# A change to a kernel

A Trainium2 kernel in raw Bass. Each change is traced through the code before it is run; then its result is given, and at the end why.

## The inputs

The reference program's inputs, by name, type and shape:

~~~text
x: float32 [4, 1024, 256]
ctx_1024: float32 [4, 77, 256]
L0_attn_in_proj_w: float32 [768, 256]
L0_attn_in_proj_b: float32 [768]
L0_attn_out_proj_w: float32 [256, 256]
L0_attn_out_proj_b: float32 [256]
L0_xattn_ln_gamma: float32 [256]
L0_xattn_ln_beta: float32 [256]
L0_xattn_w_q: float32 [256, 1024]
L0_xattn_w_kv: float32 [256, 2048]
L0_xattn_w_out: float32 [1024, 256]
L0_xattn_b_out: float32 [256]
L0_xattn_gate: float32 [1]
L0_ffn_w_gate: float32 [768, 256]
L0_ffn_w_up: float32 [768, 256]
L0_ffn_w_down: float32 [256, 768]
L1_attn_decay: float32 [16]
L1_attn_Wq: float32 [256, 256]
L1_attn_Wv: float32 [256, 256]
L1_attn_Wg: float32 [256, 256]
L1_attn_Wo: float32 [256, 256]
L1_attn_ln_gamma: float32 [256]
L1_attn_ln_beta: float32 [256]
L1_ffn_w_gate: float32 [704, 256]
L1_ffn_w_up: float32 [704, 256]
L1_ffn_w_down: float32 [256, 704]
~~~

## The kernel

This version passes the check below. Parts that the changes do not touch are left out, as marked.

~~~python
from contextlib import ExitStack, contextmanager
import concourse.bass as bass
from concourse import mybir
F32 = mybir.dt.float32
BF16 = mybir.dt.bfloat16
I32 = mybir.dt.int32
ALU = mybir.AluOpType
ACT = mybir.ActivationFunctionType
AX = mybir.AxisListType
RMAX = bass.bass_isa.ReduceOp.max
P = 128
B, S, D = 4, 1024, 256
# ... lines 13 to 15 left out
TB = S // P
NEG = -1.0e30
BIG = 1.0e30
# ... lines 19 to 26 left out
KV = 77
HX, HDX = 16, 64
# ... lines 29 to 40 left out
class Steps:
    def __init__(self, engine, sem, per=0, turn=0):
        self.engine, self.sem, self.per, self.base, self.k = engine, sem, per, turn * per, 0
    def then(self, ins):
        self.did(ins)
        self.after()
    def did(self, ins):
        self.k += 1
        ins.then_inc(self.sem, 1)
# ... lines 50 to 59 left out
PIECES = ([(0, (0, 1, 2, 3), 0, 128, 128), (1, (0, 1), 0, 256, 256), (1, (2, 3), 0, 256, 256)]
# ... lines 61 to 65 left out
DIAG = [k for k, (c, j) in enumerate(PV_STEPS) if j >= 4 * c]
# ... lines 67 to 100 left out
              + [("v", 0, i) for i in range(4)] + [("qk", 0, n, half) for n in (2, 3) for half in range(2)] + [("maxima", 0)])
LAST_JOBS = ([("at", B - 1, c, 0) for c in range(CH)] + [("outputs", GROUPS - 1, 1)] + [("at", B - 1, c, 1) for c in range(CH)]
             + [("y", B - 1, i) for i in range(4)])
JOBS = FIRST_JOBS + [j for G in range(GROUPS) for j in [job_at(G, k) for k in range(NS)] if j] + LAST_JOBS
JOB_NO = {job: n for n, job in enumerate(JOBS)}
LAST_BANKS = dict(zip(LAST_JOBS, (0, 1, 7, 2, 3, 4, 5, 0, 1)))
def job_bank(job):
    if job in LAST_BANKS:
        return LAST_BANKS[job]
    return 7 - JOB_NO[job] % 4 if JOB_NO[job] < len(FIRST_JOBS) else 7
def kept_by_act(n):
    return sum(job[0] in ("x", "v", "at") for job in JOBS[:n])
def kept_by_dve(n):
    return n - kept_by_act(n)
def stage_constants(nc, env, A):
    with ExitStack() as ctx:
        sem = ctx.enter_context(semaphores(nc))
        sb = lambda n, s, d=F32: ctx.enter_context(nc.sbuf_tensor(n, s, d))
        in_loaded, out_loaded, bias_loaded, made, turned, kept, ordered = (sem(n) for n in (
            "c_in_loaded", "c_out_loaded", "c_bias_loaded", "c_made", "c_turned", "c_kept", "c_ordered"))
        bias = sb("bias", [6, P])
        bias_dh = sb("bias_dh", [6, P])
        w_in = sb("w_in", [P, 6, D])
        w_out = sb("w_out", [P, 2, D])
        with nc.Block() as block:
            @block.sync
            def _(sp):
                sp.dma_start(w_in[:], A["L0_attn_in_proj_w"].rearrange("(m p) c -> p m c", p=P)).then_inc(in_loaded, 16)
                sp.dma_start(w_out[:], A["L0_attn_out_proj_w"].rearrange("(m p) c -> p m c", p=P)).then_inc(out_loaded, 16)
                sp.dma_start(env.X[:, 0:TB, :], A["x"][0].rearrange("(t p) c -> p t c", p=P)).then_inc(env.x_loaded[0], 16)
                sp.dma_start(env.b_out[:], A["L0_attn_out_proj_b"].partition_broadcast(P)).then_inc(env.b_out_loaded, 16)
                for b in range(1, B):
                    sp.dma_start(env.X[:, TB * b:TB * b + TB, :], A["x"][b].rearrange("(t p) c -> p t c", p=P)).then_inc(env.x_loaded[b], 16)
            @block.scalar
            def _(act):
                act.dma_start(bias[:], A["L0_attn_in_proj_b"].rearrange("(m p) -> m p", p=P)).then_inc(bias_loaded, 16)
            @block.gpsimd
            def _(pool):
                step = Steps(pool, made)
# ... lines 140 to 147 stand in the diff
                step.then(pool.memset(env.zero[:], 0.0))
            @block.tensor
            def _(pe):
                pe.wait_ge(made, 7)
                pe.wait_ge(in_loaded, 16)
                for c in range(CH):
                    for m in range(6):
                        mm = pe.transpose(env.ps[:, c * 1024 + m * P:c * 1024 + (m + 1) * P], w_in[:, m, c * P:(c + 1) * P], env.ident[:])
                    mm.then_inc(turned, 1)
                pe.wait_ge(ordered, 1)
                for k, rows in enumerate((bias_dh, bias)):
                    mm = pe.transpose(env.banks[:, 4, 8 * k:8 * k + 6], rows[:], env.ident[0:6, 0:6])
                mm.then_inc(turned, 1)
                pe.wait_ge(out_loaded, 16)
                for c in range(CH):
                    for m in range(2):
                        mm = pe.transpose(env.banks[:, 5 + c, m * P:(m + 1) * P], w_out[:, m, c * P:(c + 1) * P], env.ident[:])
                    mm.then_inc(turned, 1)
            @block.vector
            def _(dve):
                dve.wait_ge(made, 7)
                dve.tensor_copy(env.identb[:], env.ident[:]).then_inc(kept, 1)
                dve.wait_ge(bias_loaded, 16)
                dve.tensor_copy(bias_dh[:].rearrange("m (f d h) -> m f d h", f=2, d=HD0),
                                bias[:].rearrange("m (f h d) -> m f d h", f=2, h=GH)).then_inc(ordered, 1)
                for c in range(CH):
                    dve.wait_ge(turned, c + 1)
                    qk = env.ps[:, c * 1024:c * 1024 + 2 * D]
                    dve.tensor_copy(env.w_inT[:, c, 0:2 * D].rearrange("p (f d h) -> p f d h", f=8, d=HD0),
                                    qk.rearrange("p (f h d) -> p f d h", f=8, h=GH)).then_inc(kept, 1)
                    dve.tensor_copy(env.w_inT[:, c, 2 * D:3 * D], env.ps[:, c * 1024 + 2 * D:c * 1024 + 3 * D]).then_inc(kept, 1)
                dve.wait_ge(turned, CH + 1)
                dve.tensor_copy(env.b_in[:, 0:4], env.banks[:, 4, 0:4]).then_inc(kept, 1)
                dve.tensor_copy(env.b_in[:, 4:6], env.banks[:, 4, 12:14]).then_inc(kept, 1)
                for c in range(CH):
                    dve.wait_ge(turned, CH + 1 + c + 1)
                    dve.tensor_copy(env.w_outT[:, c, :], env.banks[:, 5 + c, 0:D]).then_inc(kept, 1)
                dve.wait_ge(kept, 1 + 2 * CH + 2 + CH)
def stage_self_attention(nc, env, A):
    with ExitStack() as ctx:
        sem = ctx.enter_context(semaphores(nc))
        sb = lambda n, s, d=F32: ctx.enter_context(nc.sbuf_tensor(n, s, d))
        Qs = sb("Qs", [P, NG, GH, S], BF16)
        Ks = env.XT[:].rearrange("p c n -> p (c n)").bitcast(BF16).rearrange("p (g h n) -> p g h n", g=NG, h=GH)
        V = sb("V", [P, 2, TB, H0, 32])
        PT = sb("PT", [P, 3, GH, 512])
        part = [sb(f"part{k}", [P, 2, S], BF16) for k in range(3)]
        rest = sb("rest", [P, 2, 512])
        xT = sb("xT", [P, CH, S])
        aT = xT
# ... lines 198 to 203 stand in the diff
        st = sb("st", [P, 2, 6])
        mv = sb("mv", [P, TB, 2])
        var = sb("var", [P, TB])
        rstd = sb("rstd", [P, TB])
        shift = sb("shift", [P, TB])
        banks = env.banks
        psO = banks[:, 6, :]
        parts_d = env.parts_d
        x_loaded = env.x_loaded
        ones_set = sem("a_ones_set")
        more_ones = sem("a_more_ones")
        job_done = sem("a_job_done")
        act_kept = sem("a_act_kept")
        dve_kept = sem("a_dve_kept")
        high_split = sem("a_high_split")
        rest_split = sem("a_rest_split")
        parts_out = [[sem(f"a_parts_out{n}_{half}") for half in range(2)] for n in range(4)]
        stacked = [sem(f"a_stacked{g}") for g in range(NG)]
        s_done = sem("a_s_done")
        s_maxed = sem("a_s_maxed")
        nm_split = sem("a_nm_split")
        nm_loaded = sem("a_nm_loaded")
        t_done = sem("a_t_done")
        exp_done = sem("a_exp_done")
        pv_done = sem("a_pv_done")
        o_kept = sem("a_o_kept")
        o_done = sem("a_o_done")
        res_kept = sem("a_res_kept")
        var_done = sem("a_var_done")
        rstd_done = sem("a_rstd_done")
        x_done = sem("a_x_done")
        dstep = sem("a_dstep")
        pstep = sem("a_pstep")
        masked = sem("a_masked")
        ORDER = (0, 2, 1, 3)
        HM_RUNS = ((0, 0, 0, 1, 3), (0, 3, 1, 1, 2), (1, 3, 0, 2, 1), (1, 5, 0, 1, 1))
        L_RUNS = ((0, 5, 2, 1, 1), (1, 0, 0, 3, 1))
        LOADS = sum(times for *_, times in HM_RUNS + L_RUNS)
        def scores_at(G, k, h):
            return banks[:, 3 + (GH * (NS * G + k) + h) % 3, :]
        def piece_at(G, i):
            return banks[:, (NP * G + i) % 3, :]
        with nc.Block() as block:
            @block.sync
            def _(sp):
# ... lines 249 to 289 left out
                with nc.allow_non_contiguous_dma(reason="a column per partition"):
                    for k, name in enumerate(("L0_xattn_ln_gamma", "L0_xattn_ln_beta")):
# ... lines 292 to 298 left out
            def _(pool):
                step = Steps(pool, pstep)
                def take_bias(b):
# ... lines 302 to 305 left out
                    pool.tensor_tensor(env.X[:, TB * b:TB * b + TB, :], env.X[:, TB * b:TB * b + TB, :],
                                       env.b_out[:].unsqueeze(1).broadcast_to((P, TB, D)), ALU.add).then_inc(res_kept, 1)
                def split_rest(b, n, half):
# ... lines 309 to 311 left out
                    pool.tensor_tensor(part[2][:, n % 2, cols], rest[:, half, :], part[1][:, n % 2, cols], ALU.subtract).then_inc(rest_split, 1)
                def roots(b):
# ... lines 314 to 316 left out
                    step.then(pool.tensor_tensor(var[:], mv[:, :, 1], env.eps[:, 0:TB], ALU.add))
# ... lines 318 to 334 left out
                def mask(G, k):
                    K = NS * G + k
                    pool.wait_ge(exp_done, GH * K + GH)
                    pool.affine_select(out=PT[:, K % 3, :, 0:P], in_=PT[:, K % 3, :, 0:P], compare_op=ALU.is_ge, fill=0.0, base=0,
# ... lines 339 to 353 left out
            def _(act):
# ... lines 355 to 393 left out
                def normal(b, t):
                    if t == 0:
                        act.wait_ge(rstd_done, b + 1)
                    act.activation(env.X[:, TB * b + t, :], env.X[:, TB * b + t, :], ACT.Identity, scale=rstd[:, t:t + 1],
                                   bias=shift[:, t:t + 1]).then_inc(x_done, 1)
                def place_maxima(G):
                    act.wait_ge(dve_kept, kept_by_dve(JOB_NO[("maxima", G)] + 1))
                    for s in range(3):
                        act.dma_start(Qs[ROWS + s:ROWS + s + 1, G % NG, :, :].rearrange("o h (t q) -> o (h t) q", q=P),
                                      nmT[GH * TB * s:GH * TB * (s + 1), :]).then_inc(nm_loaded, 16)
                for job in FIRST_JOBS:
                    keep(job)
                place_maxima(0)
                for G in range(GROUPS):
                    for k in range(NS):
                        if k == 9 and G < GROUPS - 1:
                            place_maxima(G + 1)
                        for h in range(GH):
                            exponent(G, k, h)
                            if h == 2:
                                keep(job_at(G, k))
                        if G % NG == 1 and G > NG and k >= 4:
                            normal(G // NG - 1, k - 4)
                for job in LAST_JOBS:
                    keep(job)
                for t in range(TB):
                    normal(B - 1, t)
            @block.vector
            def _(dve):
                step = Steps(dve, dstep)
                def split_middle(b, n, half):
                    m = ORDER[n]
                    use = 8 * b + 2 * n + half
                    dve.wait_ge(high_split, use + 1)
                    if use >= 2:
                        dve.wait_ge(rest_split, use - 1)
                    dve.scalar_tensor_tensor(rest[:, half, :], banks[:, job_bank(("qk", b, n, half)), :], env.b_in[:, m:m + 1],
                                             part[0][:, n % 2, 512 * half:512 * half + 512], ALU.add, ALU.subtract).then_inc(dve_kept, 1)
                def maxima(G, i):
                    t, heads, k0, k1, stride = PIECES[i]
# ... lines 434 to 446 stand in the diff
                    step.then(dve.tensor_tensor(nm[:, 0, :, 4:TB], nm[:, 0, :, 4:TB], nm[:, 1, :, 4:TB], ALU.min))
                    step.then(dve.tensor_copy(nmp[:, 0, :], whole))
                    step.then(dve.tensor_tensor(whole, whole, nmp[:, 0, :], ALU.subtract))
                    step.then(dve.tensor_copy(nmp[:, 1, :], whole))
                    dve.tensor_tensor(nmp[:, 2, :], whole, nmp[:, 1, :], ALU.subtract).then_inc(nm_split, 1)
                def keep_maxima(G):
                    dve.wait_ge(job_done, JOB_NO[("maxima", G)] + 1)
                    if G > 0:
                        dve.wait_ge(nm_loaded, 48 * G)
                    dve.tensor_copy(nmT[:], banks[:, job_bank(("maxima", G)), :].bitcast(BF16)[0:3 * GH * TB, 0:P]).then_inc(dve_kept, 1)
                def keep_outputs(G, c):
                    dve.wait_ge(pv_done, NS * G + (4 if c == 0 else NS))
                    dve.tensor_copy(OT[:], psO).then_inc(o_kept, 1)
                def normalise(G, c):
                    job = ("outputs", G, c)
                    dve.wait_ge(job_done, JOB_NO[job] + 1)
                    g = G % NG
                    o = banks[:, job_bank(job), :].rearrange("p (t h d) -> p t h d", t=4, h=GH)
                    step.then(dve.reciprocal(rec[:], o[:, :, :, HD0]))
                    out = at[:, 4 * c:4 * c + 4, g * 64:g * 64 + 64].rearrange("p t (h d) -> p t h d", h=GH)
                    dve.tensor_tensor(out, o[:, :, :, 0:HD0], rec[:].unsqueeze(3).broadcast_to((P, 4, GH, HD0)),
                                      ALU.mult).then_inc(dve_kept, 1)
                def add_output(b, i):
                    dve.wait_ge(job_done, JOB_NO[("y", b, i)] + 1)
                    if i == 0:
                        dve.wait_ge(res_kept, b + 1)
                    X = env.X[:, TB * b + 2 * i:TB * b + 2 * i + 2, :]
                    dve.tensor_tensor(X, banks[:, job_bank(("y", b, i)), :].rearrange("p (t n) -> p t n", t=2), X, ALU.add).then_inc(dve_kept, 1)
                def output_stats(b, i):
                    dve.wait_ge(dve_kept, kept_by_dve(JOB_NO[("y", b, i)] + 1))
                    if i == 0 and b > 0:
                        dve.wait_ge(rstd_done, b)
                    step.did(dve.bn_stats(st[:, 0, :], env.X[:, TB * b + 2 * i, :]))
                    step.then(dve.bn_stats(st[:, 1, :], env.X[:, TB * b + 2 * i + 1, :]))
                    dve.nop(nofuse=True)
                    step.did(dve.bn_aggr(mv[:, 2 * i, :], st[:, 0, :]))
                    ins = dve.bn_aggr(mv[:, 2 * i + 1, :], st[:, 1, :])
                    if i < 3:
                        step.then(ins)
                    else:
                        step.after()
                        ins.then_inc(var_done, 1)
# ... lines 489 to 528 left out
            def _(pe):
                def turn_x(b, c, half):
# ... lines 531 to 533 left out
                    for q in range(4):
                        mm = pe.transpose(o[:, q * P:(q + 1) * P], env.X[:, TB * b + 4 * half + q, c * P:(c + 1) * P], env.ident[:])
# ... lines 536 to 550 left out
                def turn_maxima(G):
                    pe.wait_ge(nm_split, G + 1)
                    pe.transpose(banks[:, job_bank(("maxima", G)), :].bitcast(BF16)[0:3 * GH * TB, 0:P], nmp[:].rearrange("p s n -> p (s n)"),
                                 env.identb[:]).then_inc(job_done, 1)
                def turn_outputs(G, c):
                    pe.wait_ge(o_kept, 2 * G + c + 1)
                    o = banks[:, job_bank(("outputs", G, c)), :]
                    for q in range(4):
                        mm = pe.transpose(o[:, q * P:(q + 1) * P], OT[:, q * P:(q + 1) * P], env.ident[:])
                    mm.then_inc(job_done, 1)
                def turn_at(b, c, half):
                    o = banks[:, job_bank(("at", b, c, half)), :]
                    for q in range(4):
                        mm = pe.transpose(o[:, q * P:(q + 1) * P], at[:, 4 * half + q, c * P:(c + 1) * P], env.ident[:])
                    mm.then_inc(job_done, 1)
                def project_out(b, i):
                    o = banks[:, job_bank(("y", b, i)), :]
                    for a in range(2):
                        t = 2 * i + a
                        for c in range(CH):
                            mm = pe.matmul(o[:, a * D:(a + 1) * D], aT[:, c, t * P:(t + 1) * P], env.w_outT[:, c, :], start=c == 0, stop=c == CH - 1)
                    mm.then_inc(job_done, 1)
                def begin(job):
                    if job[0] == "x":
                        turn_x(*job[1:])
                    if job[0] == "qk":
                        project_qk(*job[1:])
                    if job[0] == "v":
                        project_v(*job[1:])
                    if job[0] == "maxima":
                        turn_maxima(*job[1:])
                    if job[0] == "outputs":
                        turn_outputs(*job[1:])
                    if job[0] == "at":
                        turn_at(*job[1:])
                    if job[0] == "y":
                        project_out(*job[1:])
                def all_kept_before(n):
                    pe.wait_ge(act_kept, kept_by_act(n))
                    pe.wait_ge(dve_kept, kept_by_dve(n))
                def piece(G, i):
                    t, heads, k0, k1, stride = PIECES[i]
                    if i == 0:
                        pe.wait_ge(stacked[G % NG], 16 * LOADS * (G // NG + 1))
# ... lines 595 to 607 stand in the diff
                    q0, q1 = max(512 * c, P * j), 512 * (c + 1)
                    n = GH * (NS * G + k) + h
                    if k == 0 and h == 0:
                        pe.wait_ge(nm_loaded, 48 * (G + 1))
                    if n >= 3:
                        pe.wait_ge(exp_done, n - 2)
                    o = scores_at(G, k, h)
                    mm = pe.matmul(o[:, 0:q1 - q0], Ks[0:ROWSM, G % NG, h, j * P:(j + 1) * P], Qs[0:ROWSM, G % NG, h, q0:q1], start=True, stop=True)
                    mm.then_inc(t_done, 1)
                def weigh(G, k):
                    c, j = PV_STEPS[k]
                    q0, q1 = max(512 * c, P * j), 512 * (c + 1)
                    K = NS * G + k
                    if j >= 4 * c:
                        pe.wait_ge(masked, masked_to(G, k))
                    else:
                        pe.wait_ge(exp_done, GH * K + GH)
                    if j == 0 and 2 * G + c > 0:
                        pe.wait_ge(o_kept, 2 * G + c)
                    for h in range(GH):
                        mm = pe.matmul(psO[32 * h:32 * h + 32, q0 - 512 * c:512], V[:, (G // NG) % 2, j, GH * (G % NG) + h, :],
                                       PT[:, K % 3, h, 0:q1 - q0], start=j == 0, stop=j == 4 * c + 3, skip_group_check=True)
                    mm.then_inc(pv_done, 1)
                for n, job in enumerate(FIRST_JOBS[:-1]):
                    if job == ("qk", 0, 0, 0):
                        pe.wait_ge(act_kept, kept_by_act(n))
                    elif n >= 4:
                        pe.wait_ge(act_kept, kept_by_act(n - 3))
                        if kept_by_dve(n - 3) > 0:
                            pe.wait_ge(dve_kept, kept_by_dve(n - 3))
                    begin(job)
                for i in range(NP):
                    piece(0, i)
                for i in range(3):
                    piece(1, i)
                all_kept_before(len(FIRST_JOBS) - 1)
                turn_maxima(0)
                for i in range(3, AHEAD):
# ... lines 646 to 698 left out
def stage_cross_weights(nc, env, A):
    with ExitStack() as ctx:
        sem = ctx.enter_context(semaphores(nc))
        sb = lambda n, s, d=F32: ctx.enter_context(nc.sbuf_tensor(n, s, d))
        CK = B * KV
# ... lines 704 to 717 left out
        first = {kind: min(n for n, j in enumerate(JOBS) if j[0] == kind) for kind in ("kv", "g", "vw")}
# ... lines 719 to 725 left out
        with nc.Block() as block:
            @block.sync
            def _(sp):
# ... lines 729 to 732 left out
                for n, (kind, at) in enumerate(JOBS):
# ... lines 734 to 739 left out
            def keep(engine, copy, parity):
                for n, (kind, at) in enumerate(JOBS):
# ... lines 742 to 745 left out
                    if kind == "ctx":
                        ins = copy(cT[:, at, :], o[:, 0:CK], 1.0)
                    elif kind == "wq":
                        ins = copy(wqT[:, at:at + 2, :], o.rearrange("p (m n) -> p m n", m=2), 1.0)
                    elif kind == "kv":
                        ins = copy(kvT[:, at, :], o[:, 0:CK], 1.0)
                    elif kind == "g":
                        h, c = at
                        ins = copy(env.G[:, :, c, h * KV:(h + 1) * KV], o[:, 0:CK].rearrange("p (b k) -> p b k", b=B), HDX ** -0.5)
                    else:
# ... lines 756 to 760 left out
                        ins = copy(vws[:, k % 4, :, :], o[0:KV, :].rearrange("p (b n) -> p b n", b=2), tanh_gate[0:KV, :])
                    ins.then_inc(kept[parity], 1)
# ... lines 763 to 775 left out
            def _(pe):
                pe.wait_ge(raw.loaded, 112)
                for n, (kind, at) in enumerate(JOBS):
# ... lines 779 to 821 left out
def stage_cross_attention(nc, env, A):
    with ExitStack() as ctx:
        sem = ctx.enter_context(semaphores(nc))
        sb = lambda n, s, d=F32: ctx.enter_context(nc.sbuf_tensor(n, s, d))
# ... lines 826 to 853 left out
        with nc.Block() as block:
# ... lines 855 to 858 left out
            def _(dve):
                dve.memset(Pr[:, :, HK:HK + 1], 1.0).then_inc(ones, 1)
                def statistics1(n, u):
                    dve.wait_ge(stat1, n)
                    dve.bn_stats(st[:], env.X[:, tile(n), :]).then_inc(dve_step, 1)
# ... lines 864 to 866 left out
                def inner(n, u):
# ... lines 868 to 870 left out
                    dve.tensor_scalar(xn[:, u:u + 1, :], env.X[:, tile(n), :], mv[:, u, 0, 0:1], rstd[:, u, 0:1],
                                      ALU.subtract, ALU.mult).then_inc(xn_done, 1)
                def maxima(n, u, k):
# ... lines 874 to 878 left out
                    dve.tensor_reduce(nmx[:, u, h0:h1], a, AX.X, ALU.max, negate=True).then_inc(maxed, 1)
# ... lines 880 to 896 left out
                def add(n, u):
# ... lines 898 to 900 left out
                    dve.tensor_tensor(r[:, u:u + 1, :], psY[:, 0:D].unsqueeze(1), env.X[:, tile(n), :], ALU.add).then_inc(added, 1)
# ... lines 902 to 907 left out
                def finish(n, u):
# ... lines 909 to 912 left out
                    dve.tensor_scalar(xo[:, u, :], r[:, u, :], mv[:, u, 1, 0:1], rstd[:, u, 1:2], ALU.subtract, ALU.mult).then_inc(fin, 1)
                    dve.wait_ge(fin, n + 1)
                    dve.tensor_reduce(env.amax[:, tile(n)], xo[:, u, :], AX.X, ALU.max, apply_absolute_value=True).then_inc(biggest, 1)
# ... lines 916 to 925 left out
                def step(n, u):
# ... lines 927 to 931 left out
                    if after_start(n, 1):
                        add(n - 1, v)
# ... lines 934 to 951 left out
                add(NT - 1, 1)
# ... lines 953 to 955 left out
            def _(pool):
                def root(n, u, which, stat, out):
                    pool.wait_ge(stat, n + 1)
                    pool.tensor_tensor(var[:, u, which:which + 1], mv[:, u, which, 1:2], env.eps[:, 0:1], ALU.add).then_inc(vared[which], 1)
# ... lines 960 to 965 left out
                def store(n, u):
                    pool.wait_ge(fin, n + 1)
                    pool.tensor_copy(env.X[:, tile(n), :], xo[:, u:u + 1, :]).then_inc(stored, 1)
# ... lines 969 to 979 left out
            def _(act):
                def exps(n, u):
                    for k, (h0, h1) in enumerate(BANK_HEADS):
# ... lines 983 to 988 left out
                        for h in range(h0, h1):
                            ins = act.activation(Pr[:, u, h * KV:(h + 1) * KV], psS[:, u, k, (h - h0) * KV:(h - h0 + 1) * KV], ACT.Exp,
                                                 bias=nmx[:, u, h:h + 1], accum_out=tot[:, u, h:h + 1])
                        ins.then_inc(exped, 1)
                def keep_inner(n, u):
# ... lines 994 to 996 left out
                    for c in range(CH):
                        ins = act.activation(xnT[:, u, c, :], psM[:, c * P:(c + 1) * P], ACT.Identity,
                                             scale=env.x_gb[:, 0, c:c + 1], bias=env.x_gb[:, 1, c:c + 1])
                    ins.then_inc(xn_kept, 1)
# ... lines 1001 to 1090 left out
class Tail:
    def __init__(self, nc, ctx, sem, env, name, slots, psX, scale=None, turned=True, shifts=False, room=None):
        sb = lambda n, s, d=F32: ctx.enter_context(nc.sbuf_tensor(name + n, s, d))
        self.env, self.psX, self.scale, self.slots, self.is_turned = env, psX, scale, slots, turned
# ... lines 1095 to 1105 left out
    def add(self, dve, n, u, y, apart=False):
        r = self.r[:, u:u + 1, :]
        x = self.env.X[:, bass.ds(self.place(n), 1), :]
        y = y.unsqueeze(1)
        if self.scale is None:
            ins = dve.tensor_tensor(r, y, x, ALU.add)
        else:
            ins = dve.scalar_tensor_tensor(out=r, in0=y, scalar=self.scale, in1=x, op0=ALU.mult, op1=ALU.add)
        ins.then_inc(self.added, 1)
# ... lines 1115 to 1124 left out
    def root(self, pool, n, u):
        pool.wait_ge(self.stat, n + 1)
        pool.tensor_tensor(self.var[:, u:u + 1], self.mv[:, u, 1:2], self.env.eps[:, 0:1], ALU.add).then_inc(self.vared, 1)
        pool.wait_ge(self.vared, n + 1)
        pool.tensor_tensor(self.rstd[:, u:u + 1], self.var[:, u:u + 1], self.env.mhalf[:, 0:1], ALU.pow).then_inc(self.rooted, 1)
    def finish(self, dve, n, u, reused=True, to=None):
# ... lines 1131 to 1136 left out
        dve.tensor_scalar(x, r, self.mv[:, u, 0:1], self.rstd[:, u:u + 1],
                          ALU.subtract, ALU.mult).then_inc(self.fin, 1)
    def root_and_shift(self, pool, n, u):
# ... lines 1140 to 1143 left out
        pool.tensor_tensor(self.shift[:, u:u + 1], self.env.zero[:, 0:1], self.shift[:, u:u + 1], ALU.subtract).then_inc(self.shifted, 1)
    def finish_scaled(self, act, n, u, x, r):
        act.wait_ge(self.shifted, 2 * n + 2)
        act.activation(x, r, ACT.Identity, scale=self.rstd[:, u:u + 1], bias=self.shift[:, u:u + 1]).then_inc(self.fin, 1)
    def store(self, pool, n, u):
        pool.wait_ge(self.fin, n + 1)
        pool.tensor_copy(self.env.X[:, bass.ds(n, 1), :], self.xo[:, u:u + 1, :]).then_inc(self.stored, 1)
# ... lines 1151 to 1166 left out
def stage_scale(nc, env, name, amax, unit, scale, factor):
    with ExitStack() as ctx:
        sem = ctx.enter_context(semaphores(nc, name))
        sb = lambda n, s, d=F32: ctx.enter_context(nc.sbuf_tensor(name + n, s, d))
# ... lines 1171 to 1174 left out
        with nc.Block() as block:
            @block.vector
            def _(dve):
                step = Steps(dve, chain)
                dve.tensor_reduce(most[:], amax, AX.XY, ALU.max).then_inc(reduced, 1)
                dve.wait_ge(turned, 1)
                step.then(dve.tensor_reduce(row[:], ROW, AX.X, ALU.max))
# ... lines 1182 to 1199 left out
class Ffn0Weights:
    def __init__(self, nc, ctx, env):
# ... lines 1202 to 1204 left out
        self.scale, self.inv = (ctx.enter_context(nc.sbuf_tensor("f_" + n, [P, 3 * self.nb], F32)) for n in ("scale", "inv"))
# ... lines 1206 to 1214 left out
    def quantise(self, dve, n):
# ... lines 1216 to 1223 left out
        def done(ins):
            self.steps += 1
            ins.then_inc(self.quantised, 1)
        if part == 0:
# ... lines 1228 to 1231 left out
            done(dve.tensor_reduce(s, b, AX.X, ALU.max, apply_absolute_value=True))
# ... lines 1233 to 1239 left out
        elif part == 2:
            dve.wait_ge(self.quantised, self.steps)
            done(dve.tensor_scalar(w, w, MAGIC, MAGIC, ALU.add, ALU.subtract))
# ... lines 1243 to 1245 left out
def stage_ffn0_weights(nc, env, unit_x, scale_x):
    with ExitStack() as ctx:
        sem = ctx.enter_context(semaphores(nc, "fw_"))
        sb = lambda n, s, d=F32: ctx.enter_context(nc.sbuf_tensor("fw_" + n, s, d))
# ... lines 1250 to 1258 left out
        with nc.Block() as block:
            @block.vector
            def _(dve):
                dve.tensor_reduce(most[:], env.amax[:], AX.X, ALU.max).then_inc(reduced, 1)
# ... lines 1263 to 1281 left out
            def _(pe):
                for n, (src, m, c) in enumerate(turns):
# ... lines 1284 to 1288 left out
def stage_ffn0(nc, env, A):
    with ExitStack() as ctx:
        sem = ctx.enter_context(semaphores(nc, "f0_"))
        sb = lambda n, s, d=F32: ctx.enter_context(nc.sbuf_tensor(n, s, d))
        env.wguT, env.wdT = sb("wguT", [P, CH, 2, F0]), sb("wdT", [P, M0, D])
# ... lines 1294 to 1321 left out
        with ExitStack() as inner, nc.Block() as block:
# ... lines 1323 to 1326 left out
            def _(dve):
                dve.memset(magic[:], MAGIC)
                step = Steps(dve, x_int)
                for b in range(NBLK):
                    x = env.XT[:, :, BLK * b:BLK * (b + 1)]
                    step.then(dve.tensor_scalar(x, x, f_x, MAGIC, ALU.mult, ALU.add))
                    step.then(dve.tensor_scalar(x, x, MAGIC, None, ALU.subtract))
                for b in range(NBLK):
                    for m in range(M0):
                        dve.wait_ge(g_kept, M0 * b + m + 1)
                        dve.tensor_reduce(most_h[:, b, m:m + 1], block_of(b)[:, m, :], AX.X, ALU.max,
# ... lines 1338 to 1340 left out
                dve.tensor_reduce(most_g, most_h[:].rearrange("p b m -> p (b m)"), AX.X, ALU.max).then_inc(g_reduced, 1)
                dve.wait_ge(g_turned, 1)
                step = Steps(dve, g_chain)
                step.then(dve.tensor_reduce(row[0:1, :], ROW[0:1, :], AX.X, ALU.max))
# ... lines 1345 to 1352 left out
                def sig_to_int(j):
                    dve.wait_ge(g_scaled, j + 1)
                    dve.tensor_scalar(unit_of(j), unit_of(j), MAGIC, None, ALU.subtract).then_inc(g_int, 1)
                def largest(j):
                    dve.wait_ge(prod, j + 1)
                    dve.tensor_reduce(most_s[:, j:j + 1], unit_of(j), AX.XY, ALU.max, apply_absolute_value=True).then_inc(h_maxed, 1)
                def limit(j):
                    dve.wait_ge(sig_scaled, j + 1)
                    dve.tensor_scalar(SG[:, j % 2, :, :], SG[:, j % 2, :, :], MAGIC, 65535.0, ALU.subtract, ALU.min).then_inc(sig_int, 1)
                sig_to_int(0)
                for j in range(UNITS):
# ... lines 1364 to 1367 left out
                    for i in range(M0 // 2):
                        m = M0 // 2 * (j % 2) + i
                        dve.wait_ge(u_done, M0 // 2 * j + i + 1)
                        dve.tensor_reduce(most_u[:, j // 2, m:m + 1], ps[:, m, :], AX.X, ALU.max, apply_absolute_value=True).then_inc(u_maxed, 1)
# ... lines 1372 to 1376 left out
                dve.tensor_reduce(most_us[:, 0:1], most_u[:].rearrange("p b m -> p (b m)"), AX.X, ALU.max).then_inc(us_reduced, 1)
# ... lines 1378 to 1381 left out
                dve.tensor_reduce(most_us[:, 1:2], most_s[:], AX.X, ALU.max).then_inc(us_reduced, 1)
                dve.wait_ge(us_turned, 1)
                step = Steps(dve, us_chain)
                step.then(dve.tensor_reduce(row[:], ROW, AX.X, ALU.max))
# ... lines 1386 to 1391 left out
                def prod_to_int(b):
                    dve.wait_ge(h_step, PAIRS * (b + 1))
                    dve.tensor_scalar(block_of(b), block_of(b), MAGIC, None, ALU.subtract).then_inc(h_int, 1)
                prod_to_int(0)
                for b in range(NBLK):
                    dve.wait_ge(h_int, b + 1)
                    for i in range(PAIRS):
                        dve.wait_ge(v_int, M0 * b + 2 * i + 2)
                        Hi = block_of(b)[:, 2 * i:2 * i + 2, :]
                        dve.scalar_tensor_tensor(out=Hi, in0=U[:, 2 * i:2 * i + 2, :], scalar=-MAGIC, in1=Hi, op0=ALU.add, op1=ALU.mult).then_inc(hu, 1)
                    if b + 1 < NBLK:
                        prod_to_int(b + 1)
                    for i in range(PAIRS):
                        dve.wait_ge(hu, PAIRS * b + i + 1)
                        dve.tensor_reduce(most_h[:, b, i:i + 1], block_of(b)[:, 2 * i:2 * i + 2, :], AX.XY, ALU.max,
# ... lines 1407 to 1485 left out
        with ExitStack() as inner:
            OQ = env.room[:, 0:2 * M0 * P].rearrange("p (u m q) -> p u m q", u=2, m=M0)
            tail = Tail(nc, inner, sem, env, "f0", 2, ps[:, 2, :], scale=s_o, room=env.room[:, 2 * M0 * P:2 * M0 * P + 4 * D])
            with nc.Block() as block:
# ... lines 1490 to 1493 left out
                def _(dve):
                    def to_int(n, u):
                        dve.wait_ge(o_step, n + 1)
                        dve.tensor_scalar(OQ[:, u, :, :], OQ[:, u, :, :], MAGIC, None, ALU.subtract).then_inc(o_int, 1)
                    to_int(0, 0)
                    def step(n, u):
# ... lines 1500 to 1504 left out
                        tail.add(dve, n, u, ps[:, u, 0:D])
# ... lines 1506 to 1569 left out
class RetentionRaw:
# ... lines 1571 to 1575 left out
    def load(self, nc, sp, A):
        for k, name in enumerate(("Wv", "Wq", "Wg", "Wo")):
            sp.dma_start(self.W[:, :, k, :], A["L1_attn_" + name].rearrange("(m p) c -> p m c", p=P)).then_inc(self.loaded, 16)
        with nc.allow_non_contiguous_dma(reason="a column per partition"):
            for k, name in enumerate(("L1_attn_ln_gamma", "L1_attn_ln_beta")):
                sp.dma_start(self.gb[:, k, :], A[name].rearrange("(c p) -> p c", p=P)).then_inc(self.loaded, 16)
            heads = A["L1_attn_decay"]
            for h in range(16):
                sp.dma_start(self.lam[16 * (h % 8):16 * (h % 8) + 16, h // 8:h // 8 + 1],
                             heads[h:h + 1].partition_broadcast(16)).then_inc(self.loaded, 16)
def stage_retention(nc, env, A):
    with ExitStack() as ctx:
        sem = ctx.enter_context(semaphores(nc, "r_"))
        sb = lambda n, s, d=F32: ctx.enter_context(nc.sbuf_tensor("r_" + n, s, d))
# ... lines 1590 to 1643 left out
        with nc.Block() as block:
# ... lines 1645 to 1672 left out
            def _(dve):
                def scan(n, half):
                    for m in range(CH):
# ... lines 1676 to 1680 left out
                        dve.tensor_tensor_scan(state[:, m, :], lam[:, m:m + 1].broadcast_to((P, BLK)), ps[:, m, :], initial,
                                               ALU.mult, ALU.add).then_inc(scanned, 1)
# ... lines 1683 to 1686 left out
                def inner(n):
# ... lines 1688 to 1698 left out
                    for t in range(4):
                        dve.tensor_scalar(z[:, t, :], ps[:, 6 + t // 2, (t % 2) * D:(t % 2) * D + D], mv[:, t, 0:1], rstd[:, t:t + 1],
                                          ALU.subtract, ALU.mult).then_inc(z_done, 1)
# ... lines 1702 to 1705 left out
                def refine(g):
# ... lines 1707 to 1717 left out
                    dve.scalar_tensor_tensor(out=roots, in0=rough_inv, scalar=3.0, in1=roots, op0=ALU.add, op1=ALU.mult).then_inc(measured, 1)
                def split_context(half):
# ... lines 1720 to 1724 left out
                    step.then(dve.tensor_tensor(small, rows, parts[:, :, 0, :], ALU.subtract))
                    step.then(dve.tensor_copy(parts[:, :, 1, :], small))
                    step.then(dve.tensor_tensor(parts[:, :, 2, :], small, parts[:, :, 1, :], ALU.subtract))
                scan(0, 0)
                def step(n, half, last):
# ... lines 1730 to 1736 left out
                    for t in range(6):
                        if t < 4:
                            dve.wait_ge(o_done, 4 * n + t + 1)
                            tail.add(dve, 4 * n + t, t, ps[:, 6 + t // 2, (t % 2) * D:(t % 2) * D + D], apart=True)
# ... lines 1741 to 1756 left out
            def _(pool):
                def step(n, half, last):
                    pool.wait_ge(stats, 4 * n + 4)
                    pool.tensor_tensor(var[:], mv[:, :, 1], env.eps[:, 0:4], ALU.add).then_inc(vared, 1)
# ... lines 1761 to 1766 left out
                pool.memset(env.costs[:], BIG).then_inc(env.costs_set, 1)
# ... lines 1768 to 1775 left out
            def _(act):
# ... lines 1777 to 1805 left out
                for b in range(B):
                    act.activation(sq[0:KV, 0, 0:D], context[:, b, :], ACT.Square, accum_out=aa[:, b:b + 1]).then_inc(squared, 1)
# ... lines 1808 to 1911 left out
class Ffn1Weights:
    def __init__(self, nc, ctx, sem, env):
        sb = lambda n, s, d=F32: ctx.enter_context(nc.sbuf_tensor("g_" + n, s, d))
        self.env = env
# ... lines 1916 to 1920 left out
        self.scale, self.inv = sb("scale", [P, self.NB]), sb("inv", [P, self.NB])
# ... lines 1922 to 1924 left out
        self.turns = [(w[0:rows(m), m, c * P:(c + 1) * P], rows(m), P, env.wguT[:, c, k, m * P:m * P + rows(m)])
                      for k, w in enumerate((self.gate, self.up)) for c in range(CH) for m in range(M1)]
# ... lines 1927 to 1938 left out
    def quantise(self, dve, k):
# ... lines 1940 to 1943 left out
        scale, inv = self.scale[:, part * n:(part + 1) * n], self.inv[:, part * n:(part + 1) * n]
# ... lines 1945 to 1948 left out
        if at == 0:
            dve.nop(nofuse=True)
            dve.tensor_reduce(inv, blocks, AX.X, ALU.max, apply_absolute_value=True).then_inc(self.quantised, 1)
# ... lines 1952 to 1967 left out
        if at == 5:
            dve.wait_ge(self.quantised, 10 * part + 7)
            dve.tensor_tensor(W, W, self.magic[:], ALU.add).then_inc(self.quantised, 1)
        if at == 6:
            dve.wait_ge(self.quantised, 10 * part + 8)
            dve.tensor_tensor(W, W, self.magic[:], ALU.subtract).then_inc(self.quantised, 1)
# ... lines 1974 to 1976 left out
    def turn(self, pe):
        pe.wait_ge(self.quantised, 20)
        for k, (src, r, q, dst) in enumerate(self.turns):
# ... lines 1980 to 1982 left out
    def keep(self, act):
        for k, (src, r, q, dst) in enumerate(self.turns):
# ... lines 1985 to 1987 left out
def stage_warping(nc, env, A):
    with ExitStack() as ctx:
        sem = ctx.enter_context(semaphores(nc, "d_"))
        sb = lambda n, s, d=F32: ctx.enter_context(nc.sbuf_tensor("d_" + n, s, d))
# ... lines 1992 to 2012 left out
        with nc.Block() as block:
            @block.gpsimd
            def _(pool):
                pool.memset(rows[:, 0, 1:W1], BIG).then_inc(bound, 1)
# ... lines 2017 to 2020 left out
                for sign in (1, -1):
                    step.then(pool.affine_select(
                        out=start[:], in_=start[:], compare_op=ALU.is_ge, fill=0.0, base=-sign * (CHUNKS - 1),
# ... lines 2024 to 2040 left out
            def _(dve):
# ... lines 2042 to 2045 left out
                def encode(s0, s1):
                    dve.scalar_tensor_tensor(out=choice[:, s0:s1, :], in0=choice[:, s0:s1, :], scalar=0.5, in1=steep[:, s0:s1, :],
                                             op0=ALU.subtract, op1=ALU.min).then_inc(coded, 1)
                dve.wait_ge(bound, 3)
                dve.wait_ge(env.costs_in, 16 * B)
                for s in range(SLOTS):
# ... lines 2052 to 2056 left out
                    dve.tensor_tensor_scan(rows[:, s + 1, 1:W1], choice[:, s, :], costs[:, s + 1, :], rows[:, s + 1, 0:1],
                                           ALU.min, ALU.add).then_inc(scanned, 1)
# ... lines 2059 to 2068 left out
                dve.tensor_reduce(rows[:, 0, W5 - end:W5 - end + 1], start[:], AX.X, ALU.max).then_inc(blank, 1)
# ... lines 2070 to 2106 left out
def stage_ffn1(nc, env, A, out):
    with ExitStack() as ctx:
        sem = ctx.enter_context(semaphores(nc, "h_"))
        sb = lambda n, s, d=F32: ctx.enter_context(nc.sbuf_tensor("h_" + n, s, d))
        NX, NH = D // QB, F1 // QB
        most = sb("most", [P, NX + NH])
        scale = sb("scale", [P, 3, NX + NH])
# ... lines 2114 to 2134 left out
        tile = lambda n: env.X[:, place(n):place(n) + 1, :]
# ... lines 2136 to 2146 left out
        with nc.Block() as block:
# ... lines 2148 to 2268 left out
            def _(dve):
# ... lines 2270 to 2276 left out
                def reduce_x(m):
                    dve.wait_ge(first.fin, m + 1)
                    dve.nop(nofuse=True)
                    dve.tensor_reduce(most[:, 0:NX], blocks(m), AX.X, ALU.max, apply_absolute_value=True).then_inc(x_reduced, 1)
                def reduce_h(m):
                    dve.wait_ge(h_done, m + 1)
                    dve.nop(nofuse=True)
                    dve.tensor_reduce(most[:, NX:NX + NH], split(h[:, m % 3, :]), AX.X, ALU.max, apply_absolute_value=True).then_inc(h_reduced, 1)
# ... lines 2285 to 2299 left out
                def add_step(y, r, x):
                    return dve.scalar_tensor_tensor(out=y, in0=r, scalar=MAGIC4, in1=x, op0=ALU.add, op1=ALU.add)
                def take_step(y, r):
                    return dve.scalar_tensor_tensor(out=y, in0=y, scalar=MAGIC4, in1=r, op0=ALU.subtract, op1=ALU.subtract)
                def step(n):
# ... lines 2305 to 2309 left out
                    if has_first:
# ... lines 2311 to 2313 left out
                        first.add(dve, n + 3, v, ps[:, E, 0:D], apart=True)
# ... lines 2315 to 2324 left out
                    if has_final:
# ... lines 2326 to 2328 left out
                        final.add(dve, n - 3, w, ps[:, Y, 0:D], apart=True)
# ... lines 2330 to 2374 left out
                    if exists(n - 2):
                        m = n - 2
                        pool.wait_ge(h_round, m + 1)
                        if later(m, 2):
                            pool.wait_ge(h_turned, 2 * (m - 1))
                        pool.tensor_tensor(split(hq[:, m % 2, :]), split(h[:, m % 3, :]), spread(scale[:, m % 3, NX:NX + NH], F1),
                                           ALU.mult).then_inc(h_quantised, 1)
                    if exists(n + 3):
                        first.root_and_shift(pool, n + 3, (n + 3) % 2)
                    if exists(n - 3):
                        final.root_and_shift(pool, n - 3, (n - 3) % 2)
                pipeline(step)
            @block.sync
            def _(sp):
                for n in range(NT):
                    u = n % 2
                    sp.wait_ge(final.fin, n + 1)
                    sp.dma_start(out_tiles[:, place(n):place(n) + 1, :], final.xo[:, u:u + 1, :]).then_inc(out_sent[u], 16)
                for u in range(2):
                    sp.wait_ge(out_sent[u], 16 * (NT // 2))
def decoder(nc, A, out):
    env = Env()
    with ExitStack() as ctx:
        sb = lambda n, s, d=F32: ctx.enter_context(nc.sbuf_tensor(n, s, d))
        env.banks = ctx.enter_context(nc.psum_tensor("banks", [P, 8, 512], F32))
        env.X = sb("X", [P, NT, D])
        env.ident = sb("ident", [P, P])
        env.identb = sb("identb", [P, P], BF16)
        env.mhalf, env.eps, env.zero = sb("mhalf", [P, 8]), sb("eps", [P, 8]), sb("zero", [P, 1])
        env.amax = sb("amax", [P, NT])
        env.XT = sb("XT", [P, CH, T])
        env.ctx3 = sb("ctx3", [KV, B, 3, D], BF16)
        env.x_gb = sb("x_gb", [P, 2, CH])
        env.cross_raw = CrossRaw(nc, ctx, env)
        with ExitStack() as c1:
            sb1 = lambda n, s, d=F32: c1.enter_context(nc.sbuf_tensor(n, s, d))
            env.parts_d = nc.dram_tensor("parts_d", [B, NG, 2, 3, HD0, GH, S], BF16, kind="Internal").ap()
            env.ps = env.banks[:, 0:4, :].rearrange("p a n -> p (a n)")
# ... lines 2413 to 2419 stand in the diff
            env.w_outT = sb1("w_outT", [P, CH, D])
            stage_constants(nc, env, A)
            stage_self_attention(nc, env, A)
        env.D_d = nc.dram_tensor("D_d", [B, GROUP * (SLOTS + 1) * W5], F32, kind="Internal").ap()
        env.path_d = nc.dram_tensor("path_d", [B, GROUP * SLOTS * W5], BF16, kind="Internal").ap()
        env.room = sb("room", [P, 18 * D])
        env.f0_weights = Ffn0Weights(nc, ctx, env)
        env.retention_raw = RetentionRaw(nc, ctx, env)
        with ExitStack() as c3:
            sb3 = lambda n, s, d=F32: c3.enter_context(nc.sbuf_tensor(n, s, d))
            env.G = sb3("G", [P, B, CH, HK])
            env.VW = sb3("VW", [P, B, KC, D])
            stage_cross_weights(nc, env, A)
            stage_cross_attention(nc, env, A)
        stage_ffn0(nc, env, A)
        sem = ctx.enter_context(semaphores(nc, "w1_"))
        env.costs_set, env.costs_blank, env.costs_in, env.path_first, env.path_rest = (sem(n) for n in (
            "costs_set", "costs_blank", "costs_in", "path_first", "path_rest"))
        env.path = sb("path", [KV, B, S], BF16)
        env.wguT = sb("wguT1", [P, CH, 2, F1])
        env.wdT = sb("wdT1", [P, M1, D])
        with ExitStack() as c4:
            env.costs = c4.enter_context(nc.sbuf_tensor("costs", [LANES, (SLOTS + 1) * W5], F32))
            env.weights = Ffn1Weights(nc, c4, sem, env)
            stage_retention(nc, env, A)
            stage_warping(nc, env, A)
        stage_ffn1(nc, env, A, out)
_INS = ("x", "ctx_1024", "L0_attn_in_proj_w", "L0_attn_in_proj_b", "L0_attn_out_proj_w", "L0_attn_out_proj_b",
        "L0_xattn_ln_gamma", "L0_xattn_ln_beta", "L0_xattn_w_q", "L0_xattn_w_kv", "L0_xattn_w_out", "L0_xattn_b_out",
        "L0_xattn_gate", "L0_ffn_w_gate", "L0_ffn_w_up", "L0_ffn_w_down", "L1_attn_decay", "L1_attn_Wq", "L1_attn_Wv",
        "L1_attn_Wg", "L1_attn_Wo", "L1_attn_ln_gamma", "L1_attn_ln_beta", "L1_ffn_w_gate", "L1_ffn_w_up", "L1_ffn_w_down")
def kernel(**inputs):
    import numpy as _np
    import concourse.bacc as _bacc
    from concourse import mybir as _mybir
    from concourse.bass_utils import run_bass_kernel_spmd as _run
    nc = _bacc.Bacc("TRN2", target_bir_lowering=False, num_devices=1)
    arrays, A = {}, {}
    for name in _INS:
        a = _np.ascontiguousarray(inputs[name])
        arrays[f"in_{name}_dram"] = a
        A[name] = nc.dram_tensor(f"in_{name}_dram", a.shape, _mybir.dt.from_np(a.dtype), kind="ExternalInput").ap()
# ... lines 2462 to 2465 left out
~~~

## The check

Each version is built for the chip and then run in the instruction-level simulator with its race detector on. The run must end, and the outputs must be finite and agree with the reference within bounds. A version can fail by a data race, a semaphore race, a deadlock, NaN or inf, wrong values, a read of memory that it has not written, or a refusal by the build. The simulator fills memory that was never written with NaN and refuses most reads of bytes that still belong to an earlier tile.

## Change 1, to the kernel above

~~~diff
--- before.py
+++ after.py
@@ -140,8 +140,8 @@
                 step.then(pool.memset(env.ident[:], 0.0))
                 step.then(pool.affine_select(out=env.ident[:], in_=env.ident[:], compare_op=ALU.not_equal, fill=1.0,
                                              base=0, pattern=[[-1, P]], channel_multiplier=1))
-                step.then(pool.memset(env.mask_qk[:], 0.0))
-                step.then(pool.affine_select(out=env.mask_qk[:], in_=env.mask_qk[:], compare_op=ALU.is_ge, fill=NEG,
+                step.then(pool.memset(env.late[:], 0.0))
+                step.then(pool.affine_select(out=env.late[:, 512 - P:512], in_=env.late[:, 512 - P:512], compare_op=ALU.is_ge, fill=BIG,
                                              base=0, pattern=[[-1, P]], channel_multiplier=1))
                 step.then(pool.memset(env.mhalf[:], -0.5))
                 step.then(pool.memset(env.eps[:], EPS))
@@ -198,6 +198,7 @@
         at = sb("at", [P, TB, D])
         OT = sb("OT", [P, 512])
         nm = sb("nm", [P, 2, GH, TB])
+        masked_s = sb("masked_s", [P, 512])
         nmp = sb("nmp", [P, 3, GH * TB], BF16)
         nmT = sb("nmT", [3 * GH * TB, P], BF16)
         rec = sb("rec", [P, 4, GH])
@@ -434,13 +435,14 @@
                     dve.wait_ge(s_done, NP * G + i + 1)
                     if i == 0 and G > 0:
                         dve.wait_ge(nm_split, G)
-                    out = nm[:, k0 // 512, heads[0]:heads[-1] + 1, t:t + 1]
-                    a = piece_at(G, i)
-                    if len(heads) > 1:
-                        a = a[:, 0:len(heads) * stride].rearrange("p (h k) -> p h k", k=stride)
-                    else:
-                        out, a = nm[:, k0 // 512, heads[0], t:t + 1], a[:, 0:k1 - k0]
-                    dve.tensor_reduce(out, a, AX.X, ALU.max, negate=True).then_inc(s_maxed, 1)
+                    a, w = piece_at(G, i), k1 - k0
+                    if k1 < P * (t + 1):
+                        dve.tensor_reduce(nm[:, k0 // 512, heads[0], t:t + 1], a[:, 0:w], AX.X, ALU.max, negate=True).then_inc(s_maxed, 1)
+                        return
+                    for n, h in enumerate(heads):
+                        ins = dve.tensor_tensor_reduce(out=masked_s[:, 0:w], in0=env.late[:, 512 - w:512], in1=a[:, n * stride:n * stride + w], scale=1.0,
+                                                       scalar=BIG, op0=ALU.subtract, op1=ALU.min, accum_out=nm[:, k0 // 512, h, t:t + 1])
+                    ins.then_inc(s_maxed, 1)
                 def split_maxima(G):
                     whole = nm[:, 0, :, :].rearrange("p h t -> p (h t)")
                     dve.wait_ge(s_maxed, NP * (G + 1))
@@ -595,13 +597,9 @@
                     if NP * G + i >= 3:
                         pe.wait_ge(s_maxed, NP * G + i - 2)
                     o = piece_at(G, i)
-                    diag = k1 == P * (t + 1)
                     for a, h in enumerate(heads):
                         mm = pe.matmul(o[:, a * stride:a * stride + k1 - k0], Qs[0:ROWS, G % NG, h, t * P:(t + 1) * P],
                                        Ks[0:ROWS, G % NG, h, k0:k1], start=True, stop=True)
-                        if diag:
-                            e = a * stride + k1 - k0
-                            mm = pe.matmul(o[:, e - P:e], env.identb[:], env.mask_qk[:], start=False, stop=True, skip_group_check=True)
                     mm.then_inc(s_done, 1)
                 def scores(G, k, h):
                     c, j = PV_STEPS[k]
@@ -2413,7 +2411,7 @@
             sem1 = c1.enter_context(semaphores(nc, "in_"))
             env.x_loaded = [sem1(f"x_loaded{b}") for b in range(B)]
             env.b_out_loaded = sem1("b_out_loaded")
-            env.mask_qk = sb1("mask_qk", [P, P], BF16)
+            env.late = sb1("late", [P, 512])
             env.b_in = sb1("b_in", [P, 6])
             env.b_out = sb1("b_out", [P, D])
             env.w_inT = sb1("w_inT", [P, CH, 3 * D])
~~~

### Trace

1. The hunks in order.
 a. `stage_constants`, Pool: `mask_qk` ([P, P] bf16, NEG) gives way to `late` ([P, 512] fp32, BIG in part of the last 128 columns).
 b. `stage_self_attention`: new SBUF tensor `masked_s` [P, 512] fp32.
 c. `maxima(G, i)` on DVE: off-diagonal pieces keep `tensor_reduce`; the others run one `tensor_tensor_reduce` per head. It reads `late` and the PSUM piece, writes `masked_s` and a column of `nm`, and increments `s_maxed` once.
 d. `piece(G, i)` on PE: the identity-times-mask matmul is removed; `s_done` stays.
 e. `decoder`: allocation of `late` in place of `mask_qk`.

2. Count of `made`. The Pool steps are memset ident, affine_select ident, memset late, affine_select late, memset mhalf, memset eps, memset zero: seven. PE and DVE wait `made, 7`, unchanged. `then` calls `did` and then `after`; the body of `after` is left out, but memset and then in-place select is the pattern used for `ident`, and the new pair goes through the same call. The select touches columns 384 to 511, all inside the memset's 0 to 511.

3. Contents of `late`. The predicate is base 0 + p - col >= 0 over 128 columns; where true the input 0.0 stays, elsewhere BIG is filled. Row p is the query and col is the key inside the diagonal block, so keys after the query get BIG. Columns 0 to 383 stay 0. The old mask had the same predicate and pattern, with NEG.

4. Does the window line up? `late[:, 512 - w:512]` ends where the diagonal ends. Piece 0: t=0, k 0..128, w=128, window 384..512, all triangle. Piece 1: t=1, k 0..256, w=256, window 256..512: 128 zeros and then the triangle, and the diagonal block is keys 128..255. For a piece of w=512 (t=3) the window is 0..512, triangle on keys 384..511. For t=7 in its second half, k0=512 and k1=1024, again w=512 and the triangle is on keys 896..1023. Every printed piece reads `a[:, n * stride:n * stride + w]`, the columns the PE wrote with `a * stride`. The lines that build the later pieces are left out; both `late` and the bank are 512 wide, and the old code needed each piece to fit one bank.

5. Is the branch test the complement of the old one? Old: `diag = k1 == P * (t + 1)`. New: plain when `k1 < P * (t + 1)`. A piece with k1 above it would have been an unmasked future block in the old kernel, so it is likely not there. The plain branch uses `heads[0]` only. Could an off-diagonal piece hold two heads? With `k0 // 512` as the only key slot in `nm`, and its combine restricted to `4:TB`, each row tile has one piece per head and half. An off-diagonal piece for t >= 4 must then cover all of 0..512, a full bank, so it holds one head. For t < 4 the sole piece must end at the diagonal.

6. Value of the reduction. op0 gives late - score: -score where allowed, about BIG where not. op1 min with starting value BIG gives min(-score) = -max(score). That is what `negate=True` after max gave. In fp32 1e30 minus a score is finite. Each row has its own diagonal key, so BIG never wins in a diagonal piece. The second half of row tile t >= 4 contains the diagonal, and `ALU.min` combines the halves, consistent with negated maxima. The sign is right. The fill is never written to the scores themselves, and `scores` makes its own product, with masking after exp by `affine_select` on `PT`.

7. Legality of the new operands. `in0` is SBUF fp32 and `in1` is PSUM fp32: one PSUM tensor input, as the Trainium skill's PSUM page demands. Output and accumulator are SBUF, fp32. All start at partition 0, so the two-SBUF-inputs hang rule does not apply. Whether this builder call takes subtract and min with these keywords is not settled by any page; the accumulator output itself is described for DVE.

8. Is the rewrite of `masked_s` by the next head a race? Piece 0 issues four reductions, each writing `masked_s[:, 0:128]` with no wait. Nobody reads `masked_s`. All writes come from one engine, whose queue is strict FIFO, and the Trainium skill's VectorE page says the next op does not start until the pipeline empties. The stale-read warning on that page concerns read after write, and here no value is read back. An overlap would leave only dead bytes. The detector's treatment of such a pair is the remaining doubt, though this is ordered issue on one in-order engine.

9. Only the last head increments `s_maxed`. Does that cover heads 0 to 2? The readers are `split_maxima`, after `dve.wait_ge(s_maxed, NP * (G + 1))`, and the PE, which reuses a bank after `s_maxed >= NP*G + i - 2`. The earlier reductions start and drain before the last on the same FIFO engine, so its completion follows their reads and their accumulator writes. The accumulators go to distinct columns `nm[:, k0 // 512, h, t:t+1]`. Reuse of `nm` in the next group is held by `if i == 0 and G > 0: dve.wait_ge(nm_split, G)`.

10. Counts. Each piece gives one `s_maxed`: the early return follows a `then_inc`, and the loop path has one `ins.then_inc`. Piece 37 or any middle one is the same. `mm` is assigned in the head loop, so `mm.then_inc(s_done, 1)` is the last head's matmul; MATMULs complete in program order.

11. PSUM bits without the mask matmul. Each head's matmul has `start=True, stop=True`; in piece 0 the second head clears the bank's bits but not the data of the first, and nothing accumulates afterwards. The removal only simplifies this.

12. First reader of `late`: DVE in the next stage, whose own stream had already passed `made >= 7` in `stage_constants`, after the select. No reader of `mask_qk` remains in the printed lines.

13. Space. Growth is 2048 - 256 + 2048 = 3840 bytes per partition. Taking NG=4, HD0=16, H0=16, NT=32: outer tensors 72660, `c1` 11288, self-attention 127952, total 211900 against about 208 KiB. That leaves about 900 bytes for `CrossRaw`, whose size is left out. It was not large before: the old total was 208060, leaving about 4800. XT's 32768 bytes could carry the raw weights as a view, but the printed lines do not tell. This total therefore cannot be closed and is a true risk of a refusal.

14. Weighing. Masks, sign, window, counts and ordering all hold. The riskiest new access is the uncounted accumulator write of the earlier heads into `nm`, closed by `ins.then_inc(s_maxed, 1)` on an in-order engine with `dve.wait_ge(s_maxed, NP * (G + 1))`. Residual risks are the space in step 13 and the builder's view of step 7, both on unseen ground. A pass is forecast.

Verdict before the run: it passes the check (chance of passing: 73 in 100).

### Result

The version was refused by the build.

~~~text
AssertionError: tensor_tensor_reduce: (op0=subtract, op1=min) has no custom-DVE op; supported combos are [('add', 'add'), ('add', 'max'), ('add', 'min'), ('mult', 'add'), ('mult', 'max'), ('subtract', 'max')]
  line 2420, in decoder: stage_self_attention(nc, env, A)
  line 422, in stage_self_attention: @block.vector
  line 504, in _: maxima(0, i)
  line 443, in maxima: ins = dve.tensor_tensor_reduce(out=masked_s[:, 0:w], in0=env.late[:, 512 - w:512], in1=a[:, n * stride:n * stride + w], scale=1.0,
~~~

## Trying a fix

Step 7 left open whether the builder takes subtract with min. The message answers it: `tensor_tensor_reduce` in `maxima` has no custom-DVE op for (op0=subtract, op1=min). The call that change 1 added for the diagonal pieces set this off; the other failing lines only lead to it. A listed pair is needed. `('add', 'max')` fits if `late` holds `NEG` and the start value is `NEG`: it yields the positive maximum of the masked scores. `nm` must then hold positive maxima everywhere, so the plain branch drops `negate=True` and the two halves combine with `ALU.max`. The negation moves into the two existing lines of `split_maxima` that write `nmp[:, 0, :]` and the first remainder, so no `step` is added or lost.

~~~diff
--- before.py
+++ after.py
@@ -142,5 +142,5 @@
                                              base=0, pattern=[[-1, P]], channel_multiplier=1))
                 step.then(pool.memset(env.late[:], 0.0))
-                step.then(pool.affine_select(out=env.late[:, 512 - P:512], in_=env.late[:, 512 - P:512], compare_op=ALU.is_ge, fill=BIG,
+                step.then(pool.affine_select(out=env.late[:, 512 - P:512], in_=env.late[:, 512 - P:512], compare_op=ALU.is_ge, fill=NEG,
                                              base=0, pattern=[[-1, P]], channel_multiplier=1))
                 step.then(pool.memset(env.mhalf[:], -0.5))
@@ -438,16 +438,16 @@
                     a, w = piece_at(G, i), k1 - k0
                     if k1 < P * (t + 1):
-                        dve.tensor_reduce(nm[:, k0 // 512, heads[0], t:t + 1], a[:, 0:w], AX.X, ALU.max, negate=True).then_inc(s_maxed, 1)
+                        dve.tensor_reduce(nm[:, k0 // 512, heads[0], t:t + 1], a[:, 0:w], AX.X, ALU.max).then_inc(s_maxed, 1)
                         return
                     for n, h in enumerate(heads):
                         ins = dve.tensor_tensor_reduce(out=masked_s[:, 0:w], in0=env.late[:, 512 - w:512], in1=a[:, n * stride:n * stride + w], scale=1.0,
-                                                       scalar=BIG, op0=ALU.subtract, op1=ALU.min, accum_out=nm[:, k0 // 512, h, t:t + 1])
+                                                       scalar=NEG, op0=ALU.add, op1=ALU.max, accum_out=nm[:, k0 // 512, h, t:t + 1])
                     ins.then_inc(s_maxed, 1)
                 def split_maxima(G):
                     whole = nm[:, 0, :, :].rearrange("p h t -> p (h t)")
                     dve.wait_ge(s_maxed, NP * (G + 1))
-                    step.then(dve.tensor_tensor(nm[:, 0, :, 4:TB], nm[:, 0, :, 4:TB], nm[:, 1, :, 4:TB], ALU.min))
-                    step.then(dve.tensor_copy(nmp[:, 0, :], whole))
-                    step.then(dve.tensor_tensor(whole, whole, nmp[:, 0, :], ALU.subtract))
+                    step.then(dve.tensor_tensor(nm[:, 0, :, 4:TB], nm[:, 0, :, 4:TB], nm[:, 1, :, 4:TB], ALU.max))
+                    step.then(dve.tensor_scalar(nmp[:, 0, :], whole, -1.0, None, ALU.mult))
+                    step.then(dve.scalar_tensor_tensor(out=whole, in0=whole, scalar=-1.0, in1=nmp[:, 0, :], op0=ALU.mult, op1=ALU.subtract))
                     step.then(dve.tensor_copy(nmp[:, 1, :], whole))
                     dve.tensor_tensor(nmp[:, 2, :], whole, nmp[:, 1, :], ALU.subtract).then_inc(nm_split, 1)
~~~

The pair add and max is in the printed list. The first part becomes the rounded negated maximum and the remainder is `-whole - nmp[:, 0, :]`, so the three parts sum as before. Counts and space stay, and the earlier build had already passed this stage's allocations before the block. The main doubt is one the refusal hid: successive heads and pieces rewrite `masked_s` with no wait, which the race detector may report. A pass is somewhat more likely than not. Chance of passing: 60 in 100.

The patched version failed with a data race.

~~~text
RaceCondition: Single-core race (core 0)
WRITE(masked_s) without proper synchronization with prior op WRITE(masked_s) which is DVE instruction #20, but this WRITE is only synchronized with DVE instructions through #17.
Prior Instruction I-2948 : DVE TENSOR_TENSOR_REDUCE_ADD_MAX wait:S[a_s_done]>=1 out=[dt.float32@masked_s_set:[[512, 128], [1, 128]], dt.float32@nm_set:[[64, 128], [1, 1]]] in=[dt.float32@late_set+384:[[512, 128], [1, 128]], dt.float32@banks_set:[[4096, 128], [1, 128]], -1000000000000000000000000000000, 1] isa_opcode=174 verify=True op_name=TENSOR_TENSOR_REDUCE_ADD_MAX rd1_en=True subdim=0 shape=CustomDveShape.TTSS imm2=0.0 row=1 perf_max=0 stateful=False 
[cut]
~~~

### A second try, on top of the first

The refusal is gone, and the patch fell short on a race that it had hidden. Prior write #20 is a `TENSOR_TENSOR_REDUCE_ADD_MAX` waiting `a_s_done` >= 1, reading `late_set+384` and writing columns 0 to 127 of `masked_s`: head 0 of piece 0. The later write, covered only through #17, is most likely head 1's, since the loop reuses `masked_s[:, 0:w]` with no wait. Step 8 took in-order issue as enough; the detector does not. Within a piece the heads can have separate columns: `n * stride` spans four times 128 in piece 0 and two times 256 in pieces 1 and 2. Later pieces still overlap earlier ones, so each needs a wait for their writes. Every piece adds one to `s_maxed`, at its last reduction, so `NP * G + i` counts all earlier pieces.

~~~diff
--- before.py
+++ after.py
@@ -440,6 +440,8 @@
                         dve.tensor_reduce(nm[:, k0 // 512, heads[0], t:t + 1], a[:, 0:w], AX.X, ALU.max).then_inc(s_maxed, 1)
                         return
+                    if NP * G + i > 0:
+                        dve.wait_ge(s_maxed, NP * G + i)
                     for n, h in enumerate(heads):
-                        ins = dve.tensor_tensor_reduce(out=masked_s[:, 0:w], in0=env.late[:, 512 - w:512], in1=a[:, n * stride:n * stride + w], scale=1.0,
+                        ins = dve.tensor_tensor_reduce(out=masked_s[:, n * stride:n * stride + w], in0=env.late[:, 512 - w:512], in1=a[:, n * stride:n * stride + w], scale=1.0,
                                                        scalar=NEG, op0=ALU.add, op1=ALU.max, accum_out=nm[:, k0 // 512, h, t:t + 1])
                     ins.then_inc(s_maxed, 1)
~~~

Heads of one piece now write disjoint columns, as they already read disjoint columns of a 512-wide bank. The wait counts only increments from earlier pieces on the same queue, so it cannot deadlock if pieces run in order, which the `s_done` and `s_maxed` counts already presume. No count or size changes. What remains is whether the last head's increment covers the earlier heads for the detector; its phrase "through #17" suggests that it does. Values have not been checked yet. Chance of passing: 82 in 100.

The patched version passed the check.

The run confirms the pair, the signs and the ordering on the check's inputs; it was not run on a chip. The patch cures the refusal. Its wait in `maxima` adds order between writes of `masked_s` that nobody reads. That wait and the separate columns change no value that is used: they only meet the race detector's demand. Neither of the two was tested alone. Step 8 did not settle on issue order: it called the detector's treatment "the remaining doubt".

## Why change 1 failed

The builder has a custom DVE op only for the pairs that its message lists. Before the change, `maxima` called only `tensor_reduce` with `negate=True`, which needs no such pair.

The runs showed a second fault, hidden by the refusal. For the race detector, two writes of the same bytes by DVE need a wait or an explicit drain between them even when both come from that one engine and nobody reads the result. The old reductions had no scratch output: each wrote only its own columns of `nm`, and a reuse in the next group waited on `nm_split`.

On a chip. The build refuses this version, so no program exists and nothing reaches a chip.

The trace in hindsight. Step 7 met the place and left it: "Whether this builder call takes subtract and min with these keywords is not settled by any page". Step 14 then forecast a pass and kept the builder's view only as a residual risk. The printed call shows the pair and is the only `tensor_tensor_reduce` in the printed code, so no passing line vouched for it. The list of pairs is a builder rule, known here from the message.

Step 8 asked about the right pair of writes and named the detector's treatment as a doubt, but step 14 dropped it: "Masks, sign, window, counts and ordering all hold." The first try's run reported that very pair. Step 8 also quoted the drain without its limit: the VectorE page adds that a next instruction that is not held starts earlier. That the bytes are dead was right, but the detector does not weigh whether they are read.

Step 9's conclusion holds in the check: the patched version still increments `s_maxed` only at a piece's last reduction, and it passes. Its ground that the earlier reductions "drain before the last" has the same gap as step 8: all operands start at partition 0, so by the VectorE page's rule the next reduction is not held.

Step 13 called the space total a true risk of a refusal. The patched version keeps `late` and `masked_s` at their sizes and builds, so the space sufficed.

To carry over. When a change brings in a fused reduce such as `tensor_tensor_reduce`, check its exact (op0, op1) pair against the builder's supported list before working on values or ordering. If the pair is not listed, look for a listed one that gives the same value with another fill and sign. Then treat its elementwise output as a real write: give each call its own bytes or a wait, even if nobody reads them.
